# A change to a kernel

A Trainium2 kernel in raw Bass. Each change is traced through the code before it is run; then its result is given, and at the end why.

## The inputs

The reference program's inputs, by name, type and shape:

~~~text
x: float32 [128, 128, 128]
adj: float32 [128, 128, 128]
nodemask: float32 [128, 128]
L0_gnn_W1: float32 [5, 128, 256]
L0_gnn_b1: float32 [5, 256]
L0_gnn_W2: float32 [5, 256, 128]
L0_gnn_b2: float32 [5, 128]
L0_gnn_fusion_w: float32 [5]
L0_ffn_Wg: float32 [8, 128]
L0_ffn_bg: float32 [8]
L0_ffn_W1: float32 [8, 512, 128]
L0_ffn_b1: float32 [8, 512]
L0_ffn_W2: float32 [8, 128, 512]
L0_ffn_b2: float32 [8, 128]
L1_gnn_W: float32 [128, 128]
L1_gnn_b: float32 [128]
L1_ffn_sW1: float32 [128, 128]
L1_ffn_sb1: float32 [128]
L1_ffn_sW2: float32 [128, 128]
L1_ffn_sb2: float32 [128]
L1_ffn_sW3: float32 [128, 128]
L1_ffn_sb3: float32 [128]
L1_ffn_eW1: float32 [4, 128, 128]
L1_ffn_eb1: float32 [4, 128]
L1_ffn_eW2: float32 [4, 128, 64]
L1_ffn_eb2: float32 [4, 64]
L1_ffn_eW3: float32 [4, 64, 128]
L1_ffn_eb3: float32 [4, 128]
L1_ffn_gW: float32 [128, 4]
L1_ffn_gb: float32 [4]
~~~

## The kernel

This version passes the check below. Parts that the changes do not touch are left out, as marked.

~~~python
import numpy as np
import concourse.bass as bass
from concourse import mybir
from contextlib import ExitStack
F32 = mybir.dt.float32
F16 = mybir.dt.float16
F32R = mybir.dt.float32r
I32 = mybir.dt.int32
U16 = mybir.dt.uint16
ALU = mybir.AluOpType
ACT = mybir.ActivationFunctionType
AX = mybir.AxisListType
P = 128
B = 128
N = P
D = P
R = 4
W = R * P
# ... lines 19 to 24 left out
GR = sum(GN)
NG = max(GN)
NGB = sum(GB)
GHID = 256
E0 = 8
H0 = 512
HC = H0 // P
TILE = 512
# ... lines 33 to 41 stand in the diff
E1 = 4
KV = 97
GA = 4
GWID = GHID + 2 * D + 2 + D
BIG = -3.0e38
CODE = 1024
def consts():
    i = np.arange(P)
    ident = np.eye(P, dtype=np.float32)
    sel = np.zeros((2 * GR, 2 * 32), np.float32)
# ... lines 52 to 54 left out
                sel[2 * GOFF[g] + h * GN[g] + n, 32 * h + node] = 1
    before = (i[:, None] < i[None, :]).astype(np.float32)
    b8 = (np.arange(E0)[None, :] < np.arange(E0)[:, None]).astype(np.float32)
    cf = np.concatenate([
        ident,
        np.broadcast_to(np.arange(E0, 0, -1, dtype=np.float32), (P, E0)),
        np.broadcast_to(b8.reshape(1, -1), (P, E0 * E0)),
        np.broadcast_to(np.arange(P, dtype=np.float32), (P, P)),
# ... lines 63 to 68 stand in the diff
        np.broadcast_to(np.arange(P, dtype=np.float32), (P, P)),
        np.broadcast_to(np.arange(NCOL, dtype=np.float32), (P, NCOL)),
    ], axis=1).astype(np.float16)
    selp = np.zeros((2 * R * E1, R, 2, P), np.float32)
    for k in range(R):
        for e in range(E1):
            selp[k * E1 + e::R * E1, k, e // 2, (e % 2) * 64:(e % 2) * 64 + 64] = 1
# ... lines 76 to 88 stand in the diff
    top = ExitStack()
    with top:
        def alloc(ctx, name, shape, dt=F32):
            return ctx.enter_context(nc.sbuf_tensor(name, shape, dt))
        def bank(ctx, name, shape, dt=F32):
            return ctx.enter_context(nc.psum_tensor(name, shape, dt))
        def sem(name):
            return top.enter_context(nc.semaphore(name))
# ... lines 97 to 120 left out
        cf = alloc(top, "cf", [P, CF_W])
        ch = alloc(top, "ch", [P, CH_W], F16)
        mhalf = alloc(top, "mhalf", [P, 2 * R])
        ident = cf[:, CF_ID:CF_ID + P]
        pos_i = alloc(top, "pos_i", [P, 2, B], I32)
        prob = alloc(top, "prob", [P, 2, B])
        dis = alloc(top, "dis", [P, B])
        ids = alloc(top, "ids", [P, NCOL], I32)
# ... lines 129 to 149 left out
        mask = [alloc(lgp, f"mask{k}", [P, B, E0]) for k in range(2)]
        mb = alloc(lgp, "mb", [P, B, E0], F16)
# ... lines 152 to 162 left out
        with ExitStack() as ctx:
            RG = 2 * R
# ... lines 165 to 207 left out
            xl = [alloc(ctx, f"xl{p}", [P, RG, D]) for p in range(2)]
            xt = alloc(ctx, "gxt", [P, 2, W])
            p_y = bank(ctx, "p_y", [P, R, D])
            p_z = bank(ctx, "p_z", [P, R, D])
            p_h = [bank(ctx, f"p_h{c}", [P, W]) for c in range(2)]
# ... lines 213 to 241 left out
            h_done = sem("g_h_done")
# ... lines 243 to 258 left out
            xl_ready = sem("r_xl_ready")
# ... lines 260 to 271 left out
            with nc.Block() as block:
                @block.sync
                def _(sp):
# ... lines 275 to 277 left out
                    def store(j):
                        g, b = order[j]
                        rows = GPT[g] * GN[g]
                        dst = c_d[g][b * R * rows:(b + 1) * R * rows, :].rearrange("(k r) d -> r k d", r=rows)
                        sp.wait_ge(orl_ready, j + 1)
                        sp.dma_start(dst, orl[j % 2][0:rows, :, :]).then_inc(rows_stored[j % 2], 16)
# ... lines 284 to 298 left out
                    def store_normalised(i):
                        sp.wait_ge(xl_ready, 2 * i + 2)
                        sp.dma_start(xln_d.rearrange("(b n) d -> n b d", n=N)[:, RG * i:RG * i + RG, :],
                                     xl[i % 2][:, :, :]).then_inc(xln_stored[i % 2], 16)
                    load(0)
                    sp.dma_start(cf[:, CF_ID:CF_ID + P], cf_d[:, CF_ID:CF_ID + P]).then_inc(id_loaded, 16)
                    sp.dma_start(fw[:, :], fus).then_inc(c_loaded, 16)
                    load(1)
                    sp.dma_start(cf[:, CF_ID + P:CF_W], cf_d[:, CF_ID + P:CF_W]).then_inc(rest_loaded, 16)
                    for t in TURNS:
# ... lines 309 to 331 left out
                        if t == 1:
                            sp.dma_start(ch[:, :], ch_d).then_inc(ch_loaded, 16)
# ... lines 334 to 341 left out
                def _(pool):
# ... lines 343 to 357 left out
                    def roots(b):
                        if b >= 2:
                            pool.wait_ge(xl_ready, 2 * b - 2)
# ... lines 361 to 390 left out
                def _(act):
                    for p in range(2):
                        act.sem_inc(rows_stored[p], 1)
# ... lines 394 to 400 left out
                    for t in TURNS:
# ... lines 402 to 404 left out
                        if third:
                            act.wait_ge(xln_stored[b % 2], 16 * (b // 2) + 1)
                            act.wait_ge(gnb_ready, b + 1)
                            for k in range(RG):
                                ins = nc.scalar.activation(xl[b % 2][:, k, :], xtok[:, RG * b + k, :], ACT.Identity,
                                                           scale=groot[b % 2][:, k:k + 1],
                                                           bias=gnb[b % 2][:, k:k + 1])
                                if k % R == R - 1:
                                    ins.then_inc(xl_ready, 1)
# ... lines 414 to 417 left out
                        if first:
                            act.wait_ge(xsb_ready, t + 1)
                            for k in range(R):
                                last = nc.scalar.activation(xs[p][:, k, :], xg[p][:, k, :], ACT.Identity,
                                                            scale=dsc[p][:, k:k + 1], bias=xsb[p][:, k:k + 1])
# ... lines 423 to 425 left out
                        if middle:
                            for c in range(2):
                                act.wait_ge(h_done, 2 * t + c - 1)
                                nc.scalar.activation(ht[:, c, :], p_h[c][:, :], ACT.Relu,
                                                     bias=wj[1 - p][:, GHID + 2 * D + c:GHID + 2 * D + c + 1])\
# ... lines 431 to 433 left out
                        if back:
                            act.wait_ge(os_ready, t)
                            act.wait_ge(rows_stored[p], 16 * (t // 2) - 15)
                            nc.scalar.activation(orl[p][:, :, :], os_[p][:, :, :], ACT.Relu).then_inc(orl_ready, 1)
                @block.tensor
                def _(pe):
                    def turn_rows(b, h):
                        pe.wait_ge(xl_ready, 2 * b + h + 1)
# ... lines 442 to 448 left out
                    for t in TURNS:
# ... lines 450 to 511 left out
                        if middle:
                            pe.wait_ge(w_got[q], 16 * ((t - 1) // 2) + 16)
                            pe.wait_ge(yt_ready, t)
                            for c in range(2):
                                nc.tensor.matmul(p_h[c][:, :], wj[q][:, c * P:(c + 1) * P], yt[:, :],
                                                 start=True, stop=True).then_inc(h_done, 1)
# ... lines 518 to 520 left out
                def _(dve):
                    nc.vector.memset(ones[:, :], 1.0).then_inc(set_, 1)
                    dve.sem_inc(os_ready, 1)
                    def fusion():
                        dve.wait_ge(c_loaded, 16)
                        nc.vector.reduce_max(fm[:, 0:1], fw[:, :], AX.X).then_inc(fus_s, 1)
                        dve.wait_ge(fus_s, 1)
                        nc.vector.tensor_scalar(fe[:, :], fw[:, :], fm[:, 0:1], None, ALU.subtract).then_inc(fus_s, 1)
                        dve.wait_ge(fus_exp, 1)
                        nc.vector.reduce_sum(fm[:, 1:2], fe[:, :], AX.X).then_inc(fus_s, 1)
# ... lines 531 to 533 left out
                        nc.vector.tensor_scalar(fw[:, :], fe[:, :], fm[:, 2:3], None, ALU.mult).then_inc(fus_s, 1)
# ... lines 535 to 540 left out
                    dve.sem_inc(lg_ready, 1)
# ... lines 542 to 547 left out
                    for t in TURNS:
# ... lines 549 to 557 left out
                        def step(ins):
                            ins.then_inc(tk, 1)
# ... lines 560 to 597 left out
                        if middle:
                            dve.wait_ge(y_done, t)
                            nc.vector.tensor_tensor(ys[:, :, :], p_y[:, :, :],
                                                    dinv[(t - 1) % GA][:, :].unsqueeze(2).to_broadcast([P, R, D]),
                                                    ALU.mult).then_inc(ys_ready, 1)
# ... lines 603 to 618 left out
                        if middle:
# ... lines 620 to 624 left out
                            nc.vector.tensor_scalar(b2w[q][:, :], wj[q][:, GWID - D:GWID], wb[:, jw:jw + 1],
                                                    None, ALU.mult).then_inc(b2_s, 1)
                        if first:
# ... lines 628 to 635 left out
                            nc.vector.scalar_tensor_tensor(xsb[p][:, :], mv[p][:, :, 0], -1.0, dsc[p][:, :],
                                                           ALU.mult, ALU.mult).then_inc(xsb_ready, 1)
                            dve.sem_inc(dinv_s, 1)
                        if back:
                            dve.wait_ge(z_done, t - 1)
                            nc.vector.tensor_tensor(zs[:, :, :], p_z[:, :, :],
                                                    dinv[(t - 2) % GA][:, :].unsqueeze(2).to_broadcast([P, R, D]),
                                                    ALU.mult).then_inc(zs_ready, 1)
# ... lines 644 to 660 left out
                        if search:
# ... lines 662 to 667 left out
                            step(same(wd[:, :, :], lt, tv[1]))
                        if back:
                            dve.wait_ge(o_done, t - 1)
                            dve.wait_ge(b2_s, t - 1)
                            for k in range(R):
                                last = nc.vector.scalar_tensor_tensor(os_[p][:, k, :], p_z[:, k, :],
                                                                      wdi[p][:, k:k + 1], b2w[p][:, :],
                                                                      ALU.mult, ALU.add)
                            last.then_inc(os_ready, 1)
                        if search:
                            after(8)
                            step(nc.vector.tensor_tensor(wd[:, :, :], wd[:, :, :], pri, ALU.mult))
                            nc.vector.tensor_tensor(dif[:, RG * c:RG * c + RG], tv[1][:, :], tv[0][:, :],
                                                    ALU.subtract)
                            after(9)
                            step(largest(tv[2], wd))
                        if logits:
                            dve.wait_ge(lg_done, c + 2)
                            dve.wait_ge(tk, TK * c + 8) if search else None
                            nc.vector.tensor_tensor(lt[:, :, :], p_lg.rearrange("p (b e) -> p b e", e=E0),
                                                    bgs[:, :].unsqueeze(1).to_broadcast([P, RG, E0]), ALU.add)\
                              .then_inc(lg_ready, 1)
                        if search:
                            after(10)
                            step(same(m1, wd, tv[2]))
                        if second:
                            dve.wait_ge(groot_done, b + 1)
                            nc.vector.scalar_tensor_tensor(gnb[u][:, :], gmv[u][:, :, 0], -1.0, groot[u][:, :],
                                                           ALU.mult, ALU.mult).then_inc(gnb_ready, 1)
                        if search:
                            after(11)
                            step(nc.vector.tensor_tensor(mb[:, RG * c:RG * c + RG, :], m0, m1, ALU.add))
        early.close()
        with ExitStack() as ctx:
# ... lines 702 to 742 stand in the diff
            exp_done = sem("s_exp_done")
            tot_done = sem("s_tot_done")
# ... lines 745 to 757 stand in the diff
            with nc.Block() as block:
                @block.gpsimd
                def _(pool):
# ... lines 761 to 773 stand in the diff
                    sp.dma_start(wall[:, :, :], w_exp).then_inc(w_loaded, 16)
                    for dst, src in ((wgcn[:, :], w_gcn), (bgcn[:, :], b_gcn), (maskt[:, :], mask_t),
                                     (ws[:, :], w_s), (bs[:, :], b_s), (w1[:, :, :], e_w1), (w2[:, :, :], e_w2),
# ... lines 777 to 815 stand in the diff
                    for e in range(E0):
# ... lines 817 to 839 stand in the diff
                def _(dve):
                    count = [0]
                    def step(ins):
# ... lines 843 to 856 stand in the diff
                    step(nc.vector.tensor_single_scalar(cnt_i[:, :], cnt_i[:, :], TILE.bit_length() - 1,
                                                        ALU.logical_shift_right))
                    step(nc.vector.tensor_copy(ntl[:, :], cnt_i[:, :]))
                    step(nc.vector.tensor_tensor(b8[:, :, :], ntl[:, :].unsqueeze(1).to_broadcast([P, E0, E0]),
# ... lines 861 to 906 stand in the diff
                    step(nc.vector.tensor_reduce(tex[:, :], tge[:, :, :], AX.X, ALU.add))
                    step(nc.vector.tensor_scalar(texp[:, :], tex[:, :], float(E0 - 1), None, ALU.min))
                    dve.wait_ge(exp_done, 1)
                    step(nc.vector.tensor_scalar(pm[:, :], dif[:, :], 1.0, None, ALU.add))
                    step(nc.vector.reciprocal(prob[:, 0, :], pm[:, :]))
# ... lines 912 to 923 stand in the diff
            wl = [alloc(ctx, f"wl{p}", [P, WW], F32R) for p in range(2)]
            bc = [alloc(ctx, f"bc{p}", [P, EW - WW]) for p in range(2)]
            xg = [alloc(ctx, f"exg{p}", [P, R, D]) for p in range(2)]
            xh = [alloc(ctx, f"exh{p}", [P, W], F32R) for p in range(2)]
            xl = [alloc(ctx, f"exl{p}", [P, W], F32R) for p in range(2)]
            hr = [alloc(ctx, f"ehr{k}", [P, W]) for k in range(2)]
            hh = alloc(ctx, "ehh", [P, HC, W], F32R)
            hl = alloc(ctx, "ehl", [P, HC, W], F32R)
            yt = [alloc(ctx, f"eyt{p}", [P, W]) for p in range(2)]
            yo = [alloc(ctx, f"eyo{p}", [P, R, D]) for p in range(2)]
            idx = [alloc(ctx, f"eidx{p}", [P, R], I32) for p in range(2)]
            p_x = bank(ctx, "p_ex", [P, R, D])
            p_h = [bank(ctx, f"p_eh{c}", [P, W]) for c in range(HC)]
            p_y = [bank(ctx, f"p_ey{p}", [P, W]) for p in range(2)]
            p_yo = bank(ctx, "p_eyo", [P, R, D])
            cols1 = lambda c: slice(c * P, (c + 1) * P)
            cols2 = lambda c: slice(H0 + c * D, H0 + (c + 1) * D)
# ... lines 941 to 945 left out
            xh_ready = sem("e_xh_ready")
            xl_ready = sem("e_xl_ready")
            h_done = sem("e_h_done")
            hr_ready = sem("e_hr_ready")
            hh_ready = sem("e_hh_ready")
# ... lines 951 to 957 left out
            with nc.Block() as block:
                @block.sync
                def _(sp):
                    dst = y_d.rearrange("(t p) d -> p t d", p=P)
                    for j in range(NTP):
                        p = j % 2
                        sp.wait_ge(yo_ready, j + 1)
                        sp.dma_start(dst[:, j * R:j * R + R, :], yo[p][:, :, :]).then_inc(stored[p], 16)
# ... lines 966 to 968 left out
                def _(pool):
                    def gather(j, p):
                        nc.gpsimd.tensor_copy(idx[p][:, :], ids[:, bass.ds(j * R, R)]).then_inc(idx_ready, 1)
                        pool.wait_ge(idx_ready, j + 1)
                        pool.sem_inc(passed, 1)
                        for k in range(R):
                            pool.indirect_dma_start(
                                out=xg[p][:, k, :], out_offset=None, in_=xln_d,
                                in_offset=bass.IndirectOffsetOnAxis(ap=idx[p][:, k:k + 1], axis=0))\
# ... lines 978 to 984 left out
                def _(act):
                    def evacuate(j, p):
                        act.wait_ge(x_done, j + 1)
                        nc.scalar.activation(xh[p][:, :], p_x[:, :, :].rearrange("p r d -> p (r d)"), ACT.Copy)\
                          .then_inc(xh_ready, 1)
                    def hidden(j, p, c):
                        act.wait_ge(h_done, HC * j + c + 1)
                        act.wait_ge(hl_ready, HC * j + c + 1)
                        nc.scalar.activation(hr[c % 2][:, :], p_h[c][:, :], ACT.Relu, bias=bc[p][:, c:c + 1])\
                          .then_inc(hr_ready, 1)
                        act.wait_ge(hr_ready, HC * j + c + 1)
                        nc.scalar.activation(hh[:, c, :], hr[c % 2][:, :], ACT.Copy).then_inc(hh_ready, 1)
                    def turned(j, i, p):
                        act.wait_ge(yo_done, j + 1)
                        act.wait_ge(stored[p], 8 * i + 1)
                        nc.scalar.activation(yo[p][:, :, :], p_yo[:, :, :], ACT.Copy).then_inc(yo_ready, 1)
# ... lines 1001 to 1012 left out
                        turn(j - j % 2, j % 2, j < NTP - 1, j >= 1)
                    last = NTP - 1
                    turned(last, last - last % 2, last % 2)
                @block.tensor
                def _(pe):
                    def transpose_x(j, p, half):
                        pe.wait_ge(gathered[p], half * 16 * R + 16 * R)
# ... lines 1020 to 1036 stand in the diff
                        pe.wait_ge(yt_ready, j + 1)
                        if not (isinstance(j, int) and j == 0):
                            pe.wait_ge(yo_ready, j)
                        for k in range(R):
                            last = nc.tensor.transpose(p_yo[:, k, :], yt[p][:, k * P:(k + 1) * P], ident)
                        last.then_inc(yo_done, 1)
                    def turn(i, p, after, before):
# ... lines 1044 to 1050 stand in the diff
                        up(j, p, 1)
                        if before:
                            down(j - 1, q, 3)
                        if after:
                            transpose_x(j + 1, q, (j + 1) // 2)
                        up(j, p, 2)
                        pe.wait_ge(w2_ready, j + 1)
                        down(j, p, 0)
# ... lines 1059 to 1070 left out
                def _(dve):
                    dve.sem_inc(stored[0], 1)
                    dve.sem_inc(stored[1], 1)
                    dve.sem_inc(hl_ready, 2)
                    def take(j, p, w, half, ready):
                        cols = slice(half * H0, (half + 1) * H0)
                        nc.vector.tensor_copy(wh[p][:, cols], w[:, cols]).then_inc(wh_ready, 1)
                        dve.wait_ge(wh_ready, 2 * j + half + 1)
                        nc.vector.tensor_tensor(wl[p][:, cols], w[:, cols], wh[p][:, cols].bitcast(F32),
                                                ALU.subtract).then_inc(ready, 1)
                    def of_tile(j):
                        e = dve.value_load(texp[0:1, bass.ds(j, 1)], min_val=0, max_val=E0 - 1)
                        return wall[:, bass.ds(e, 1), :].rearrange("p a w -> p (a w)")
# ... lines 1084 to 1086 left out
                    def x_lo(j, p):
                        dve.wait_ge(xh_ready, j + 1)
                        nc.vector.tensor_tensor(xl[p][:, :], p_x[:, :, :].rearrange("p r d -> p (r d)"),
                                                xh[p][:, :].bitcast(F32), ALU.subtract).then_inc(xl_ready, 1)
                    def h_lo(j, c):
                        dve.wait_ge(hh_ready, HC * j + c + 1)
# ... lines 1093 to 1124 left out
        with ExitStack() as ctx:
# ... lines 1126 to 1160 left out
            p_h = [bank(ctx, f"p_lh{k}", [P, W]) for k in range(2)]
# ... lines 1162 to 1202 left out
            h_done = sem("l_h_done")
# ... lines 1204 to 1209 left out
            with nc.Block() as block:
                @block.sync
                def _(sp):
                    def load(j, p):
                        sp.dma_start(at[p][:, :, :], a_t[:, bass.ds(R * j, R), :]).then_inc(a_loaded[p], 16)
# ... lines 1215 to 1228 left out
                def _(pool):
                    def rows(j, p, c, ks):
                        for k in ks:
                            pool.indirect_dma_start(
                                out=yg[p][:, c, k, :], out_offset=None, in_=y_d,
                                in_offset=bass.IndirectOffsetOnAxis(ap=idx[p][:, c, k:k + 1], axis=0))\
# ... lines 1235 to 1239 left out
                    def body(i, p, complete, norm, aggregate, hidden, finish):
# ... lines 1241 to 1243 left out
                        if more:
# ... lines 1245 to 1247 left out
                            pool.sem_inc(passed, 1)
# ... lines 1249 to 1263 left out
                def _(act):
                    act.sem_inc(stored[0], 1)
                    act.sem_inc(stored[1], 1)
                    act.wait_ge(set_, 2)
                    def relu(c, u, dst, bias):
                        act.wait_ge(h_done, 8 * c + u + 1)
                        nc.scalar.activation(dst, p_h[u % 2][:, :], ACT.Relu, bias=bias).then_inc(h_ready, 1)
                    def normalise(b, k, scale):
                        act.wait_ge(nb_ready[k], b + 1)
                        act.sem_inc(passed, 1)
# ... lines 1274 to 1278 left out
                    def body(i, p, complete, norm, aggregate, hidden, finish):
# ... lines 1280 to 1284 left out
                        if hidden:
                            act.wait_ge(t4_done, j - 2)
                            nc.scalar.activation(x4t[:, :], flat(p_tb), ACT.Copy).then_inc(x4t_ready, 1)
                            act.wait_ge(x4t_ready, j - 2)
                            nc.scalar.activation(x4h[:, :], x4t[:, :], ACT.Copy).then_inc(x4h_ready, 1)
                        if aggregate:
                            act.wait_ge(ag_done, j - 1)
                            nc.scalar.activation(agt[:, :], flat(p_ta), ACT.Copy).then_inc(agt_ready, 1)
# ... lines 1293 to 1295 left out
                        if aggregate:
                            act.wait_ge(hl_done, j - 1)
                            act.sem_inc(passed, 1)
                            for k in range(R):
                                last = nc.scalar.activation(gr[:, k, :], p_tb[:, k, :], ACT.Relu,
                                                            scale=dm[:, bass.ds(R * (j - 2) + k, 1)])
# ... lines 1302 to 1325 left out
                def _(pe):
                    def product(c, u, mms):
# ... lines 1328 to 1330 left out
                        last.then_inc(h_done, 1)
                    def up(c, e):
                        dst = p_h[e % 2][:, :]
# ... lines 1334 to 1338 left out
                        nc.tensor.matmul(dst, w1h[:, e, :], x4l[:, :], start=False, stop=True).then_inc(h_done, 1)
# ... lines 1340 to 1421 left out
                def _(dve):
# ... lines 1423 to 1465 left out
                    def body(i, p, complete, norm, aggregate, hidden, finish):
# ... lines 1467 to 1474 left out
                        def choice(k, r):
                            ins = nc.vector.scalar_tensor_tensor(row(j, r), yg[p][:, k, r, :],
# ... lines 1477 to 1646 left out
def layout(x, adj, nodemask, L0_gnn_W1, L0_gnn_b1, L0_gnn_W2, L0_gnn_b2, L0_gnn_fusion_w, L0_ffn_Wg, L0_ffn_bg,
# ... lines 1648 to 1674 left out
        np.zeros((P, E0, 1), f)], axis=2)
# ... lines 1676 to 1680 left out
    cf, ch, sel, selp = consts()
# ... lines 1682 to 1705 left out
~~~

## The check

Each version is built for the chip and then run in the instruction-level simulator with its race detector on. The run must end, and the outputs must be finite and agree with the reference within bounds. A version can fail by a data race, a semaphore race, a deadlock, NaN or inf, wrong values, a read of memory that it has not written, or a refusal by the build. The simulator fills memory that was never written with NaN and refuses most reads of bytes that still belong to an earlier tile.

## Change 1, to the kernel above

~~~diff
--- before.py
+++ after.py
@@ -33,9 +33,8 @@
 NT = (2 * B * N + E0 * (TILE - 1)) // TILE
 NTP = NT
 TB = 8
-TA = 2
-SC = 16
-MB = (B - SC) // TB
+MB = B // TB
+AHEAD = 5
 NCOL = NTP * R
 WW = HC * P + HC * D
 EW = WW + HC + 2
@@ -63,6 +62,9 @@
         i[:, None].astype(np.float32),
         np.broadcast_to(np.arange(NTP, dtype=np.float32), (P, NTP)),
         (i[:, None] + P * i[None, :] + CODE).astype(np.uint16).view(np.float16).astype(np.float32),
+        TILE * (i[:, None] % E0 == np.arange(E0)[None, :]).astype(np.float32),
+        P * (1.0 - (i[:, None] // E0) % 2).astype(np.float32),
+        -((i[:, None] // E0) % 2).astype(np.float32),
     ], axis=1)
     ch = np.concatenate([
         before, np.ones((P, P), np.float32),
@@ -76,13 +78,13 @@
     return cf, ch, sel, selp
 CF_ID, CF_PRI, CF_B8, CF_T, CF_P, CF_J = 0, P, P + E0, P + E0 + E0 * E0, 2 * P + E0 + E0 * E0, 2 * P + E0 + E0 * E0 + 1
 CF_C = CF_J + NTP
-CF_W = CF_C + B
+CF_Q = CF_C + B
+CF_W = CF_Q + E0 + 2
 CH_U, CH_1, CH_I, CH_H = 0, P, 2 * P, 3 * P
 CH_W = 3 * P + NCOL
 def build(nc, x_tok, x_grp, a_grp, w_grp, fus, wg, bg, w_exp, a_t, w_gcn, b_gcn, mask_t,
           w_s, b_s, e_w1, e_w2, e_w3, b_e, b_out, gw, gb, cf_d, ch_d, sel_d, selp_d, out):
     xln_d = nc.dram_tensor("xln_scratch", (B * N, D), F32, kind="Internal").ap()
-    tab_d = nc.dram_tensor("scattered_ids_scratch", (P * NCOL, 1), I32, kind="Internal").ap()
     y_d = nc.dram_tensor("expert_rows_scratch", (NTP * TILE, D), F32, kind="Internal").ap()
     c_d = [nc.dram_tensor(f"group_rows_scratch{g}", (GB[g] * R * GPT[g] * GN[g], D), F32, kind="Internal").ap()
            for g in range(len(GROUPS))]
@@ -702,41 +704,37 @@
             wide = alloc(ctx, "wide", [P, B, E0])
             dis_g = alloc(ctx, "dis_g", [P, N])
             pm = alloc(ctx, "pm", [P, B])
-            tot = alloc(ctx, "tot", [P, E0], F16)
-            tu = alloc(ctx, "tu", [P, E0, B], F16)
+            tu = alloc(ctx, "tu", [P, B, E0], F16)
             cnt_i = alloc(ctx, "cnt_i", [P, E0], I32)
             ntl = alloc(ctx, "ntl", [P, E0])
             b8 = alloc(ctx, "b8", [P, E0, E0])
             base = alloc(ctx, "base", [P, E0])
+            base4 = alloc(ctx, "base4", [P, E0], F16)
             end = alloc(ctx, "end", [P, E0])
-            base_r = alloc(ctx, "base_r", [P, E0])
-            posf = alloc(ctx, "posf", [P, B, E0])
+            totx = alloc(ctx, "totx", [P, 2, 4 * E0], F16)
+            bsel = alloc(ctx, "bsel", [P, E0])
+            bq = alloc(ctx, "bq", [P, 1])
+            win_i = alloc(ctx, "win_i", [P, MB], I32)
+            neg_win = alloc(ctx, "neg_win", [P, MB])
             pos_f = alloc(ctx, "pos_f", [P, 2, B])
             lo_i = alloc(ctx, "lo_i", [P, 2, B], I32)
-            hi_i = alloc(ctx, "hi_i", [P, 2, B], I32)
+            par_i = alloc(ctx, "par_i", [P, 2, B], I32)
+            lo2 = alloc(ctx, "lo2", [P, 2, B, 2], F16)
+            par = alloc(ctx, "par", [P, 2, B], F16)
+            val = alloc(ctx, "val", [P, 2, B, E0], F16)
+            mt = alloc(ctx, "mt", [P, 2, B // 2, 2, 4 * E0], F16)
+            lc = [alloc(ctx, f"lc{p}", [P, 2, TB, P], F16) for p in range(2)]
+            rows_ = [alloc(ctx, f"window_rows{p}", [P, P], F16) for p in range(2)]
+            gap = [alloc(ctx, f"gap{p}", [P, NCOL], F16) for p in range(2)]
+            oh = alloc(ctx, "oh", [P, MB, NCOL], F16)
+            idh = alloc(ctx, "idh", [P, NCOL], F16)
             tge = alloc(ctx, "tge", [P, NTP, E0])
             tex = alloc(ctx, "tex", [P, NTP])
-            lo_h = alloc(ctx, "lo_h", [P, 2, B], F16)
-            iota_l = alloc(ctx, "iota_l", [P, P, TB], F16)
-            hi_f = alloc(ctx, "hi_f", [P, 2, B])
-            lc = [alloc(ctx, f"lc{p}", [P, 2, P, TB], F16) for p in range(2)]
-            hh = [alloc(ctx, f"hh{p}", [P, TB, 2, NCOL], F16) for p in range(2)]
-            idh = alloc(ctx, "idh", [P, NCOL], F16)
-            gap = [alloc(ctx, f"gap{k}", [P, TA, 2, NCOL], F16) for k in range(2)]
-            neg_hi = alloc(ctx, "neg_hi", [P, 2, B])
-            neg_c = alloc(ctx, "neg_c", [P, B])
-            tab = alloc(ctx, "tab", [P, NCOL], I32)
-            idc = alloc(ctx, "idc", [P, SC], I32)
-            slot_f = alloc(ctx, "slot_f", [P, 2, SC])
-            slot = alloc(ctx, "slot", [P, 2, SC], I32)
-            tab_clear = sem("s_tab_clear")
-            tab_zeroed = sem("s_tab_zeroed")
-            slot_ready = sem("s_slot_ready")
-            scattered = sem("s_scattered")
-            tab_loaded = sem("s_tab_loaded")
-            p_rank = bank(ctx, "p_rank", [P, E0, B])
+            p_rank = [bank(ctx, f"p_rank{h}", [P, B // 2, E0]) for h in range(2)]
             p_tot = bank(ctx, "p_tot", [P, 512])
             p_cnt = bank(ctx, "p_cnt", [P, 512])
+            p_win = p_cnt[:, 2 * E0:2 * E0 + MB]
+            p_rows = [bank(ctx, f"p_rows{p}", [P, 512]) for p in range(2)]
             p_id = bank(ctx, "p_id", [P, 512])
             p_dis = bank(ctx, "p_dis", [P, 512])
             s = sem("s_steps")
@@ -745,13 +743,17 @@
             tot_ready = sem("s_tot_ready")
             tu_ready = sem("s_tu_ready")
             cnt_done = sem("s_cnt_done")
+            win_done = sem("s_win_done")
+            base_ready = sem("s_base_ready")
             rank_done = sem("s_rank_done")
+            pad_ready = sem("s_pad_ready")
             hot_ready = sem("s_hot_ready")
-            hot_used = sem("s_hot_used")
-            hi_ready = sem("s_hi_ready")
-            neg_ready = sem("s_neg_ready")
+            rows_done = sem("s_rows_done")
+            rows_ready = sem("s_rows_ready")
+            win_ready = sem("s_win_ready")
             gap_ready = sem("s_gap_ready")
-            act_hot = sem("s_act_hot")
+            gap_used = sem("s_gap_used")
+            id_done = sem("s_id_done")
             dis_turned = sem("s_dis_turned")
             deg_safe = sem("s_deg_safe")
             dis_done = sem("s_dis_done")
@@ -761,13 +763,6 @@
                     pool.wait_ge(deg_safe, 1)
                     nc.gpsimd.tensor_tensor(dis_g[:, :], deg[:, :], mhalf[:, 0:1].to_broadcast([P, N]), ALU.pow)\
                       .then_inc(dis_done, 1)
-                    pool.wait_ge(slot_ready, 1)
-                    pool.wait_ge(tab_zeroed, 16)
-                    for t in range(SC):
-                        for k in range(2):
-                            pool.indirect_dma_start(
-                                out=tab_d, out_offset=bass.IndirectOffsetOnAxis(ap=slot[:, k, t:t + 1], axis=0),
-                                in_=idc[:, t:t + 1], in_offset=None).then_inc(scattered, 16)
                     pool.wait_ge(dis_done, 1)
                 @block.sync
                 def _(sp):
@@ -777,39 +772,40 @@
                                      (w3[:, :, :], e_w3), (be[:, :], b_e), (vraw[:, :, :], b_out),
                                      (gws[:, :], gw), (gbs[:, :], gb), (selraw[:, :, :, :], selp_d)):
                         sp.dma_start(dst, src).then_inc(lc_loaded, 16)
-                    tab_rows = tab_d.rearrange("(l h) o -> l (h o)", h=NCOL)
-                    sp.wait_ge(tab_clear, 1)
-                    sp.dma_start(tab_rows, tab[:, :]).then_inc(tab_zeroed, 16)
-                    sp.wait_ge(scattered, 16 * 2 * SC)
-                    sp.dma_start(tab[:, :], tab_rows).then_inc(tab_loaded, 16)
                     sp.wait_ge(w_loaded, 16)
                     sp.wait_ge(lc_loaded, 16 * NC)
                 @block.scalar
                 def _(act):
                     nc.scalar.activation(dif[:, :], dif[:, :], ACT.Exp).then_inc(exp_done, 1)
-                    nc.scalar.activation(neg_c[:, :], cf[:, CF_C:CF_C + B], ACT.Copy, scale=-1.0)
-                    act.wait_ge(hi_ready, 1)
-                    nc.scalar.activation(neg_hi[:, :, :], hi_f[:, :, :], ACT.Copy, scale=-1.0).then_inc(neg_ready, 1)
-                    act.wait_ge(neg_ready, 1)
+                    zero = ch[:, CH_I:CH_I + 2 * E0].unsqueeze(1).to_broadcast([P, B // 2, 2 * E0])
+                    for k in range(2):
+                        for h in range(2):
+                            last = nc.scalar.activation(mt[:, k, :, h, 2 * E0 * (1 - h):2 * E0 * (1 - h) + 2 * E0],
+                                                        zero, ACT.Copy, scale=0.0)
+                    last.then_inc(pad_ready, 1)
+                    def distance(m):
+                        nc.scalar.activation(gap[m % 2][:, :], ch[:, CH_H:CH_H + NCOL], ACT.Abs,
+                                             bias=neg_win[:, m:m + 1]).then_inc(gap_ready, 1)
+                    def hot(m):
+                        act.wait_ge(gap_ready, m + 1)
+                        last = nc.scalar.activation(oh[:, m, :], gap[m % 2][:, :], ACT.Relu, scale=-1.0, bias=1.0)
+                        if m + 2 < MB:
+                            last.then_inc(gap_used, 1)
+                            act.wait_ge(gap_used, m + 1)
+                            distance(m + 2)
+                    act.wait_ge(win_ready, 1)
+                    for m in range(2):
+                        distance(m)
+                    for m in range(AHEAD):
+                        hot(m)
                     for m in range(MB):
+                        act.wait_ge(rows_done, m + 1)
                         if m >= 2:
-                            act.wait_ge(act_hot, m - 1)
-                        for t in range(TA):
-                            b = TB * m + TB - TA + t
-                            for k in range(2):
-                                last = nc.scalar.activation(gap[m % 2][:, t, k, :], ch[:, CH_H:CH_H + NCOL], ACT.Abs,
-                                                            bias=neg_hi[:, k, b:b + 1])
-                        last.then_inc(gap_ready, 1)
-                        if m >= 2:
-                            act.wait_ge(hot_used, m - 1)
-                        act.wait_ge(gap_ready, m + 1)
-                        for t in range(TA):
-                            b = TB * m + TB - TA + t
-                            for k in range(2):
-                                last = nc.scalar.activation(hh[m % 2][:, TB - TA + t, k, :], gap[m % 2][:, t, k, :],
-                                                            ACT.Relu, scale=neg_c[:, b:b + 1],
-                                                            bias=cf[:, CF_C + b:CF_C + b + 1])
-                        last.then_inc(act_hot, 1)
+                            act.wait_ge(id_done, m - 1)
+                        nc.scalar.activation(rows_[m % 2][:, :], p_rows[m % 2][:, 0:P], ACT.Copy)\
+                          .then_inc(rows_ready, 1)
+                        if m + AHEAD < MB:
+                            hot(m + AHEAD)
                 @block.tensor
                 def _(pe):
                     ones16 = ch[:, CH_1:CH_1 + P]
@@ -817,23 +813,44 @@
                         last = nc.tensor.matmul(p_tot[:, e:e + 1], mb[:, :, e], ones16[:, 0:1], start=True, stop=True)
                     last.then_inc(tot_done, 1)
                     pe.wait_ge(tot_ready, 1)
-                    nc.tensor.matmul(p_cnt[:, 0:E0], ones16, tot[:, :], start=True, stop=True).then_inc(cnt_done, 1)
+                    nc.tensor.matmul(p_cnt[:, 0:E0], ones16, totx[:, 0, 0:E0], start=True, stop=True)\
+                      .then_inc(cnt_done, 1)
+                    earlier = ch[:, CH_U:CH_U + P].rearrange("p (m t) -> p t m", t=TB)
+                    for j in range(4):
+                        for h in range(2):
+                            last = nc.tensor.matmul(p_win[32 * j:32 * j + 32, :], totx[:, h, :], earlier[:, 2 * j + h, :],
+                                                    start=(h == 0), stop=(h == 1))
+                    last.then_inc(win_done, 1)
+                    half = [slice(h * B // 2, (h + 1) * B // 2) for h in range(2)]
+                    for h in range(2):
+                        nc.tensor.matmul(p_rank[h][:, :, :], ch[:, CH_U:CH_U + P], mb[:, half[h], :],
+                                         start=True, stop=False)
                     pe.wait_ge(tu_ready, 1)
                     for h in range(2):
-                        e = slice(h * E0 // 2, (h + 1) * E0 // 2)
-                        nc.tensor.matmul(p_rank[:, e, :], ch[:, CH_U:CH_U + P],
-                                         mb[:, :, e].rearrange("p b e -> p e b"), start=True, stop=False)
-                        nc.tensor.matmul(p_rank[:, e, :], ones16, tu[:, e, :], start=False, stop=True)\
-                          .then_inc(rank_done, 1)
+                        nc.tensor.matmul(p_rank[h][:, :, :], ones16, tu[:, half[h], :], start=False, stop=False)
+                    pe.wait_ge(base_ready, 1)
+                    for h in range(2):
+                        nc.tensor.matmul(p_rank[h][:, :, :], ones16,
+                                         base4[:, :].unsqueeze(1).to_broadcast([P, B // 2, E0]),
+                                         start=False, stop=True).then_inc(rank_done, 1)
+                    def place(m):
+                        pe.wait_ge(rows_ready, m + 1)
+                        nc.tensor.matmul(p_id[:, 0:NCOL], rows_[m % 2][:, :], oh[:, m, :],
+                                         start=(m == 0), stop=(m == MB - 1)).then_inc(id_done, 1)
+                    pe.wait_ge(pad_ready, 1)
                     for m in range(MB):
                         pe.wait_ge(hot_ready, m + 1)
-                        pe.wait_ge(act_hot, m + 1)
-                        for t in range(TB):
-                            for k in range(2):
-                                last = nc.tensor.matmul(p_id[:, 0:NCOL], lc[m % 2][:, k, :, t], hh[m % 2][:, t, k, :],
-                                                        start=(m == 0 and t == 0 and k == 0),
-                                                        stop=(m == MB - 1 and t == TB - 1 and k == 1))
-                        last.then_inc(hot_used, 1)
+                        for j in range(4):
+                            for h in range(2):
+                                for k in range(2):
+                                    last = nc.tensor.matmul(p_rows[m % 2][32 * j:32 * j + 32, 0:P],
+                                                            mt[:, k, m * TB // 2 + j, h, :],
+                                                            lc[m % 2][:, k, 2 * j + h, :],
+                                                            start=(h == 0 and k == 0), stop=(h == 1 and k == 1))
+                        last.then_inc(rows_done, 1)
+                        if m >= 1:
+                            place(m - 1)
+                    place(MB - 1)
                     pe.wait_ge(dis_done, 1)
                     nc.tensor.transpose(p_dis[:, 0:N], dis_g[:, :], ident).then_inc(dis_turned, 1)
                 @block.vector
@@ -843,14 +860,18 @@
                         count[0] += 1
                         ins.then_inc(s, 1)
                         dve.wait_ge(s, count[0])
-                    nc.vector.memset(tab[:, :], 0).then_inc(tab_clear, 1)
+                    nc.vector.memset(totx[:, :, :], 0.0)
                     nc.vector.tensor_scalar(deg[:, :], deg[:, :], 1.0, 1e-8, ALU.add, ALU.add).then_inc(deg_safe, 1)
-                    nc.vector.tensor_copy(iota_l[:, :, :],
-                                               ch[:, CH_I:CH_I + P].unsqueeze(2).to_broadcast([P, P, TB]))
+                    code = cf[:, CF_C:CF_C + B].unsqueeze(2).to_broadcast([P, B, E0])
+                    step(nc.vector.tensor_tensor(val[:, 0, :, :], mask[0][:, :, :], code, ALU.mult))
                     dve.wait_ge(tot_done, 1)
-                    nc.vector.tensor_copy(tot[:, :], p_tot[:, 0:E0]).then_inc(tot_ready, 1)
-                    nc.vector.tensor_tensor(tu[:, :, :], p_tot[:, 0:E0].unsqueeze(2).to_broadcast([P, E0, B]),
-                                            ch[:, CH_U:CH_U + P].unsqueeze(1).to_broadcast([P, E0, B]), ALU.mult)\
+                    for h in range(2):
+                        last = nc.vector.tensor_copy(
+                            totx[:, h, 2 * E0 * h:2 * E0 * h + 2 * E0].rearrange("p (w e) -> p w e", e=E0),
+                            p_tot[:, 0:E0].unsqueeze(1).to_broadcast([P, 2, E0]))
+                    last.then_inc(tot_ready, 1)
+                    nc.vector.tensor_tensor(tu[:, :, :], p_tot[:, 0:E0].unsqueeze(1).to_broadcast([P, B, E0]),
+                                            ch[:, CH_U:CH_U + P].unsqueeze(2).to_broadcast([P, B, E0]), ALU.mult)\
                       .then_inc(tu_ready, 1)
                     dve.wait_ge(cnt_done, 1)
                     step(nc.vector.tensor_scalar(cnt_i[:, :], p_cnt[:, 0:E0], float(TILE - 1), None, ALU.add))
@@ -861,46 +882,64 @@
                                                  cf[:, CF_B8:CF_B8 + E0 * E0].rearrange("p (a b) -> p a b", b=E0),
                                                  ALU.mult))
                     step(nc.vector.tensor_reduce(base[:, :], b8[:, :, :], AX.X, ALU.add))
+                    nc.vector.tensor_scalar(base4[:, :], base[:, :], float(TILE // P), None, ALU.mult)\
+                      .then_inc(base_ready, 1)
+                    step(nc.vector.tensor_tensor(bsel[:, :], base[:, :], cf[:, CF_Q:CF_Q + E0], ALU.mult))
                     nc.vector.tensor_tensor(end[:, :], base[:, :], ntl[:, :], ALU.add)
-                    step(nc.vector.tensor_scalar(base_r[:, :], base[:, :], float(TILE), None, ALU.mult))
-                    for hb in range(2):
-                        dve.wait_ge(rank_done, hb + 1)
-                        e = slice(hb * E0 // 2, (hb + 1) * E0 // 2)
-                        step(nc.vector.tensor_tensor(posf[:, :, e].rearrange("p b e -> p e b"), p_rank[:, e, :],
-                                                     base_r[:, e].unsqueeze(2).to_broadcast([P, E0 // 2, B]), ALU.add))
+                    step(nc.vector.tensor_reduce(bq[:, :], bsel[:, :], AX.X, ALU.add))
+                    dve.wait_ge(win_done, 1)
+                    step(nc.vector.tensor_scalar(win_i[:, :], p_win, bq[:, 0:1], cf[:, CF_Q + E0:CF_Q + E0 + 1],
+                                                 ALU.add, ALU.add))
+                    step(nc.vector.tensor_single_scalar(win_i[:, :], win_i[:, :], P.bit_length(),
+                                                        ALU.logical_shift_right))
+                    nc.vector.tensor_scalar(neg_win[:, :], win_i[:, :], -2.0, cf[:, CF_Q + E0 + 1:CF_Q + E0 + 2],
+                                            ALU.mult, ALU.add).then_inc(win_ready, 1)
+                    nc.vector.tensor_tensor(val[:, 1, :, :], mask[1][:, :, :], code, ALU.mult)
                     for k in range(2):
-                        step(nc.vector.tensor_tensor(wide[:, :, :], mask[k][:, :, :],
-                                                     posf[:, :, :], ALU.mult))
+                        for h in range(2):
+                            b = slice(h * B // 2, (h + 1) * B // 2)
+                            if k == 0:
+                                dve.wait_ge(rank_done, h + 1)
+                            last = nc.vector.tensor_tensor(wide[:, b, :], mask[k][:, b, :], p_rank[h][:, :, :], ALU.mult)
+                        step(last)
                         step(nc.vector.tensor_reduce(pos_f[:, k, :], wide[:, :, :], AX.X, ALU.add))
                     step(nc.vector.tensor_copy(pos_i[:, :, :], pos_f[:, :, :]))
                     nc.vector.tensor_single_scalar(lo_i[:, :, :], pos_i[:, :, :], P - 1, ALU.bitwise_and)
-                    step(nc.vector.tensor_single_scalar(hi_i[:, :, :], pos_i[:, :, :], P.bit_length() - 1,
-                                                        ALU.logical_shift_right))
-                    nc.vector.tensor_copy(lo_h[:, :, :], lo_i[:, :, :])
-                    step(nc.vector.tensor_copy(hi_f[:, :, :], hi_i[:, :, :]))
-                    dve.sem_inc(hi_ready, 1)
-                    iota_c = ch[:, CH_H:CH_H + NCOL]
+                    step(nc.vector.tensor_scalar(par_i[:, :, :], pos_i[:, :, :], P.bit_length() - 1, 1,
+                                                 ALU.logical_shift_right, ALU.bitwise_and))
+                    nc.vector.tensor_copy(lo2[:, :, :, :].rearrange("p k b d -> p (k b) d"),
+                                          lo_i[:, :, :].rearrange("p k b -> p (k b)").unsqueeze(2)
+                                          .to_broadcast([P, 2 * B, 2]))
+                    step(nc.vector.tensor_copy(par[:, :, :], par_i[:, :, :]))
+                    def part(k, c, w):
+                        a = slice(c * B // 4, (c + 1) * B // 4)
+                        return [mt[:, k, a, h, 2 * E0 * h + E0 * w:2 * E0 * h + E0 * w + E0] for h in range(2)]
+                    def half_(x, k, c, h):
+                        return x[:, k, c * B // 2:(c + 1) * B // 2].rearrange("p (i h) -> p h i", h=2)[:, h, :]
+                    iota = ch[:, CH_I:CH_I + P].rearrange("p (a d) -> p a d", d=2)
                     for m in range(MB):
+                        if m % (MB // 2) == 0:
+                            c = m // (MB // 2)
+                            v = val[:, :, c * B // 2:(c + 1) * B // 2, :].rearrange("p k (i h) e -> p k h i e", h=2)
+                            for k in range(2):
+                                for h in range(2):
+                                    last = nc.vector.tensor_tensor(
+                                        part(k, c, 1)[h], v[:, k, h, :, :],
+                                        half_(par, k, c, h).unsqueeze(2).to_broadcast([P, B // 4, E0]), ALU.mult)
+                            step(last)
+                            for k in range(2):
+                                for h in range(2):
+                                    nc.vector.tensor_tensor(part(k, c, 0)[h], v[:, k, h, :, :], part(k, c, 1)[h],
+                                                            ALU.subtract)
                         if m >= 2:
-                            dve.wait_ge(hot_used, m - 1)
+                            dve.wait_ge(rows_done, m - 1)
                         for k in range(2):
-                            nc.vector.tensor_tensor(lc[m % 2][:, k, :, :], iota_l[:, :, :],
-                                                    lo_h[:, k, TB * m:TB * m + TB].unsqueeze(1)
-                                                    .to_broadcast([P, P, TB]), ALU.is_equal)
-                        for t in range(TB - TA):
-                            b = TB * m + t
-                            for k in range(2):
-                                last = nc.vector.tensor_scalar(hh[m % 2][:, t, k, :], iota_c, hi_f[:, k, b:b + 1],
-                                                               cf[:, CF_C + b:CF_C + b + 1], ALU.is_equal, ALU.mult)
+                            last = nc.vector.tensor_tensor(
+                                lc[m % 2][:, k, :, :].rearrange("p t (a d) -> p t a d", d=2),
+                                iota.unsqueeze(1).to_broadcast([P, TB, P // 2, 2]),
+                                lo2[:, k, TB * m:TB * m + TB, :].unsqueeze(2).to_broadcast([P, TB, P // 2, 2]),
+                                ALU.is_equal)
                         last.then_inc(hot_ready, 1)
-                        if m == 0:
-                            nc.vector.tensor_scalar(idc[:, :], cf[:, CF_T + B - SC:CF_T + B], float(P),
-                                                    cf[:, CF_P:CF_P + 1], ALU.mult, ALU.add)
-                            step(nc.vector.tensor_scalar(slot_f[:, :, :], hi_f[:, :, B - SC:B],
-                                                         float(1 - P * NCOL), None, ALU.mult))
-                            step(nc.vector.scalar_tensor_tensor(slot_f[:, :, :], pos_f[:, :, B - SC:B], float(NCOL),
-                                                                slot_f[:, :, :], ALU.mult, ALU.add))
-                            nc.vector.tensor_copy(slot[:, :, :], slot_f[:, :, :]).then_inc(slot_ready, 1)
                     step(nc.vector.tensor_tensor(tge[:, :, :],
                                                  cf[:, CF_J:CF_J + NTP].unsqueeze(2).to_broadcast([P, NTP, E0]),
                                                  end[:, :].unsqueeze(1).to_broadcast([P, NTP, E0]), ALU.is_ge))
@@ -912,12 +951,10 @@
                     step(nc.vector.tensor_tensor(prob[:, 1, :], dif[:, :], prob[:, 0, :], ALU.mult))
                     dve.wait_ge(dis_turned, 1)
                     nc.vector.tensor_copy(dis[:, :], p_dis[:, 0:N])
-                    dve.wait_ge(hot_used, MB)
+                    dve.wait_ge(id_done, MB)
                     step(nc.vector.tensor_copy(idh[:, :], p_id[:, 0:NCOL]))
                     step(nc.vector.tensor_scalar(ids[:, :], idh[:, :].bitcast(U16), float(-CODE), 0.0,
                                                  ALU.add, ALU.max))
-                    dve.wait_ge(tab_loaded, 16)
-                    step(nc.vector.tensor_tensor(ids[:, :], ids[:, :], tab[:, :], ALU.add))
         lgp.close()
         with ExitStack() as ctx:
             wh = [alloc(ctx, f"wh{p}", [P, WW], F32R) for p in range(2)]
@@ -1020,17 +1057,20 @@
                         for k in range(R):
                             last = nc.tensor.transpose(p_x[:, k, :], xg[p][:, k, :], ident)
                         last.then_inc(x_done, 1)
-                    def parts(dst, w_hi, w_lo, a_hi, a_lo, start, stop):
-                        nc.tensor.matmul(dst, w_hi, a_hi, start=start, stop=False)
-                        nc.tensor.matmul(dst, w_hi, a_lo, start=False, stop=False)
-                        return nc.tensor.matmul(dst, w_lo, a_hi, start=False, stop=stop)
                     def up(j, p, c):
-                        parts(p_h[c][:, :], wh[p][:, cols1(c)], wl[p][:, cols1(c)], xh[p][:, :], xl[p][:, :],
-                              True, True).then_inc(h_done, 1)
+                        nc.tensor.matmul(p_h[c][:, :], wh[p][:, cols1(c)], xh[p][:, :], start=True, stop=False)
+                        nc.tensor.matmul(p_h[c][:, :], wl[p][:, cols1(c)], xh[p][:, :], start=False, stop=False)
+                        if c == 0:
+                            pe.wait_ge(xl_ready, j + 1)
+                        nc.tensor.matmul(p_h[c][:, :], wh[p][:, cols1(c)], xl[p][:, :], start=False, stop=True)\
+                          .then_inc(h_done, 1)
                     def down(j, p, c):
+                        pe.wait_ge(hh_ready, HC * j + c + 1)
+                        nc.tensor.matmul(p_y[p][:, :], wh[p][:, cols2(c)], hh[:, c, :], start=c == 0, stop=False)
+                        nc.tensor.matmul(p_y[p][:, :], wl[p][:, cols2(c)], hh[:, c, :], start=False, stop=False)
                         pe.wait_ge(hl_ready, HC * j + c + 3)
-                        last = parts(p_y[p][:, :], wh[p][:, cols2(c)], wl[p][:, cols2(c)], hh[:, c, :], hl[:, c, :],
-                                     c == 0, c == HC - 1)
+                        last = nc.tensor.matmul(p_y[p][:, :], wh[p][:, cols2(c)], hl[:, c, :],
+                                                start=False, stop=c == HC - 1)
                         if c == HC - 1:
                             last.then_inc(y_done, 1)
                     def transpose_y(j, p):
@@ -1044,7 +1084,7 @@
                         j = i + p
                         q = 1 - p
                         pe.wait_ge(w1_ready, j + 1)
-                        pe.wait_ge(xl_ready, j + 1)
+                        pe.wait_ge(xh_ready, j + 1)
                         up(j, p, 0)
                         if before:
                             down(j - 1, q, 2)
~~~

### Trace

1. Inventory, in diff order.
 - Constants: `TA` and `SC` go, `MB = B // TB` = 16, `AHEAD = 5`.
 - `cf` gains 8+1+1 columns at `CF_Q`; `CF_W = CF_Q + E0 + 2`.
 - `tab_d`, its scatter and its two sync DMAs go.
 - Allocations: `totx`, `mt`, `val`, `oh`, `rows_`, `lo2`, `par`, `base4`, `win_i` and `neg_win` arrive. `p_rank` is split into two one-bank tensors, `p_rows` arrives with two, and `p_win` is a slice of `p_cnt`.
 - Semaphores: `win_done`, `base_ready`, `pad_ready`, `rows_done`, `rows_ready`, `win_ready`, `gap_used` and `id_done` arrive.
 - ACT, PE and DVE placement code is rewritten.
 - In the expert phase `parts` is unrolled, with waits on `xh_ready` and `hh_ready` moved earlier.

2. Space. NT = (32768+4088)//512 = 71, so NCOL = 284. Removed per partition: `hh` 18176, `gap` 4544, `posf` 4096, `iota_l` 2048, and small ones, about 34.4 KB. Added: `mt` 16384, `oh` 9088, `val` 4096, `gap` 1136, and small ones, about 34.1 KB. SBUF shrinks slightly here, and `cf` grows by 40 bytes. PSUM: `p_rank` 2, `p_tot`, `p_cnt`, `p_rows` 2, `p_id`, `p_dis` = 8 banks, which is exactly full and legal.

3. Are ranks right? `p_rank[h]` is [P,64,8] = 512 fp32, one bank. It sums `before @ mb`, `ones @ tu` and `ones @ base4`. `base4` is 4·base, and 128 rows give 512·base. 4·71 = 284 is exact in fp16. `start` comes only on the first matmul of each bank. `mask * p_rank` has one PSUM input. Positions agree with the old `posf`.

4. Are windows right? A graph gives one expert at most 128 consecutive positions, hence columns hi0 and possibly hi0+1. Row r = 16h+8w+e. `bq` adds 512·base[p%8] and column `CF_Q+E0` adds 128 for w=0. The shift is `P.bit_length()` = 8, so w=0 gives 2·((s+128)>>8) and w=1 gives 2·(s>>8)+1. Those are the even and odd columns of the pair. `neg_win` supplies the minus sign and the -1. Relu(1-|x|) is one-hot. This holds.

5. `mt` coverage. ACT zeroes `16*(1-h)` onward for 16 columns; DVE fills the other 16 by `part(k,c,w)[h]`. m=0 fills pairs 0..31 and m=8 fills 32..63. PE at m=7 reads pairs 28..31, and at m=8 reads 32..35 after `hot_ready` 9. `pad_ready` closes the padding. Codes run 1024..17407, finite fp16 patterns, with one nonzero per sum, so values survive the copies.

6. Rings. `lc[m%2]`: DVE at m=2 waits `rows_done` 1, the last at m=15 waits 14. `p_rows[0]` at m=2: PE has passed `place(0)`, which waited `rows_ready` 1, so ACT's read is over. `rows_[0]` at m=2 waits `id_done` 1. `gap`: `hot(0)` raises `gap_used` to 1 before `distance(2)`; `hot(13)` raises it to 14 before `distance(15)`. `oh[m]` is written before `rows_[m]` on ACT, a strict FIFO, and `rows_ready` m+1 closes it.

7. Could the waits form a cycle? PE needs `tot_ready`, `tu_ready`, `base_ready`. DVE emits `base_ready` after `cnt_done` and before waiting on `win_done` or `rank_done`; PE emits `cnt_done` and `win_done` before `tu_ready` is required. In the loop, ACT's m waits `rows_done` m+1, which PE gives before `place(m-1)`. At the end DVE waits `id_done` 16 and `place(15)` gives it. No cycle.

8. DVE's own order. `memset(totx)` precedes `step(val...)`, whose wait passes before the copies into `totx`. `lo2` precedes `step(par)`. `part(...,1)` is stepped before `part(...,0)` reads it. The `is_equal` operands have three free dimensions, [8,64,2]. `par_i` pairs a shift with an AND on int32, both bit operations.

9. What does sharing `p_cnt` do? PE issues
 `nc.tensor.matmul(p_cnt[:, 0:E0], ...).then_inc(cnt_done, 1)`
 and next, without any wait, eight matmuls into `p_win[32 * j:32 * j + 32, :]`, where `p_win = p_cnt[:, 2 * E0:2 * E0 + MB]`. These are bytes 64..127 of the same 2 KiB bank, in all four quadrants. DVE does `dve.wait_ge(cnt_done, 1)` and reads `p_cnt[:, 0:E0]` into `cnt_i`. Does anything place that read before or after the `p_win` writes? PE waits for no DVE semaphore until `tu_ready`, which comes after `win_done` and was raised by an op before the read. DVE waits on `win_done` only much later. So read and writes are unordered.

10. Do disjoint columns excuse it? The Trainium skill's PSUM page says a TensorE write and a VectorE read on one bank × quadrant at once collide even at disjoint columns, and that guarding must go by bank × quadrant. Eight short matmuls follow directly on the one that raises `cnt_done`. The old code had only the count matmul in that bank. The `start` on `p_win` clears bits and not data, so the counts themselves would survive; the fault is the unordered bank access.

11. Other banks. `p_tot` is not rewritten during DVE's reads. `p_rank[0]` is read while `p_rank[1]` is written, a different bank. `p_rows` alternates. `p_id` and `p_dis` are separate. DVE's later read of `p_win` follows `win_done`, and PE does not write that bank again in this Block.

12. Expert phase. The first two products of `up` need `w1_ready` and `xh_ready`; `xl` is guarded at c=0 by `xl_ready` j+1, still before the `transpose_x(j + 1, ...)` that overwrites `p_x`. `down` waits `hh_ready` 4j+c+1 and then `hl_ready` 4j+c+3, the latter offset by the initial 2. The same three products accumulate. Matmul order between chunks is unchanged, so the reuse of `hh` keeps its guard.

13. Weighing. The arithmetic, rings and waits close. One place stays open: DVE's read of `p_cnt` against PE's writes of `p_win` in the same bank, unordered in the printed lines. A detector that works by bank should report it in the step that reads the counts, before any output exists. The doubt is whether disjoint columns within a bank are judged by bank or by bytes. The forecast is a data race through a PSUM bank conflict.

Verdict before the run: it fails with a data race (chance of passing: 42 in 100).

### Result

The version failed with a data race.

~~~text
PsumBankConflict: PSUM bank conflict (core 0): DVE READ(p_cnt) and the earlier PE WRITE(p_cnt) both use PSUM bank 3, partitions 0-31, and nothing orders them: the earlier instruction is PE instruction #699 and engine DVE is only synchronized with PE instructions through #697.
Prior Instruction I-3713 :  PE Matmult out=[dt.float32@p_cnt_set+16:[[512, 32], [1, 16]]] in=[dt.float16@ch_set+1:[[668, 128], [8, 16]], dt.float16@totx_set+32:[[64, 128], [1, 32]]] start_tensor_calc=False stop_tensor_calc=True tile_size=(128, 32) tile_position=(0, 0) 
Current Instruction I-4046 : DVE TensorScalarPtr wait:S[s_cnt_done]>=1 out=[dt.int32@cnt_i_set:[[8, 128], [1, 8]]] in=[dt.float32@p_cnt_set:[[512, 128], [1, 8]], 511] op0=AluOpType.add reverse0=False op1=AluOpType.bypass reverse1=False apply_transpose=False is_tensor_scalar_addr=False is_scalar_tensor_tensor=False is_tensor_tensor_scan=False negate_second_output=False  update:S[s_steps]++1
~~~

## Trying a fix

Step 9 found this: I-3713, PE #699, is the `h = 1` write of `p_win` at quadrant 0, and DVE's I-4046 reads the counts knowing PE only through #697. The windows need another bank; `p_dis` lies idle until the final transpose, which follows the window read.

~~~diff
--- before.py
+++ after.py
@@ -734,8 +734,8 @@
             p_tot = bank(ctx, "p_tot", [P, 512])
             p_cnt = bank(ctx, "p_cnt", [P, 512])
-            p_win = p_cnt[:, 2 * E0:2 * E0 + MB]
             p_rows = [bank(ctx, f"p_rows{p}", [P, 512]) for p in range(2)]
             p_id = bank(ctx, "p_id", [P, 512])
             p_dis = bank(ctx, "p_dis", [P, 512])
+            p_win = p_dis[:, N:N + MB]
             s = sem("s_steps")
             exp_done = sem("s_exp_done")
~~~

PE never writes `p_cnt` after the count matmul, so its read is free. In `p_dis`, DVE reads `p_win` after `win_done`; `win_ready`, ACT and `rows_ready` order that read before PE's final transpose. The bank total stays eight, and columns 128 to 143 fit. The remaining risk is a fault in the new placement or expert code that the stopped run hid; the waits traced there close, so passing is likely. Chance of passing: 85 in 100.

The patched version passed the check.

The run confirms that the unordered access is gone and that the rest of change 1 passes this check; the patched version was not run on a chip. The patch cures the fault: `p_win` gets a bank in which every access is already ordered. It adds no wait and gives up neither an overlap nor a part of the change. The printed code shows no other place to mend.

## Why change 1 failed

The deciding rule, in both the message and the Trainium skill's PSUM page, is that ordering goes by bank × 32-partition quadrant, not by bytes. The original kernel kept only the count matmul in `p_cnt`, so `cnt_done` covered every write that DVE's read could meet.

On a chip the same overlap raises `PSUM_COLLISION`, and colliding reads mostly return wrong data. The small matmuls follow directly on the one that raises `cnt_done`, but DVE first runs the `tu` multiply, so whether they overlap its read in time is open. Not run.

The trace in hindsight. The forecast was right. Steps 9 and 10 decided it, and both hold. The doubt in step 13, whether disjoint columns are judged by bank or by bytes, is settled: columns 0 to 7 against 16 to 31 were refused as one bank. Step 1 is wrong in one phrase: PE's waits on `xh_ready` and `hh_ready` are new, not moved earlier, while its waits on `xl_ready` and `hl_ready` move later. Step 12's claim that `hh` keeps its guard rests partly on left-out lines of `h_lo` and of PE's `turn`. The patched version confirms that the other changes pass this check.

To carry over. When a new matmul result is placed in spare columns of a PSUM bank already in use, check that every access by another engine to the same bank and 32-partition quadrant, read or write, is ordered against the new writes; a semaphore raised by the earlier matmul does not cover matmuls issued after it.
